# A change to a kernel

A Trainium2 kernel in raw Bass. Each change is traced through the code before it is run; then its result is given, and at the end why.

## The inputs

From the reference program:

~~~python
kernel_name = 'mk_xattn_ffn_d1_seqx_r4_12f050'
~~~

The reference program's inputs, by name, type and shape:

~~~text
x: float32 [8, 256, 512]
ctx_2048: float32 [8, 256, 512]
L0_xattn_time_decay: float32 [512]
L0_xattn_time_first: float32 [512]
L0_ffn_gate_kernel: float32 [512, 8]
L0_ffn_wi_0: float32 [8, 512, 512]
L0_ffn_wi_1: float32 [8, 512, 512]
L0_ffn_wo: float32 [8, 512, 512]
~~~

## The kernel

This version passes the check below. Parts that the changes do not touch are left out, as marked.

~~~python
from contextlib import ExitStack
import concourse.bass as bass
from concourse import mybir
P = 128
B, T, C = 8, 256, 512
NTOK = B * T
NT = NTOK // P
NC = C // P
GT = 4
NG = NT // GT
GW = GT * P
EX, M = 8, 512
# ... lines 13 to 15 left out
CT = 5
# ... lines 17 to 19 left out
JT = NT
OOB = NTOK
OV = max(n * min(JT - CT, JT) if 2 * n <= 4 else (2 * NTOK + n * (P - 1)) // P - CT * n
         for n in range(1, EX + 1) if n <= 2 or (2 * NTOK + n * (P - 1)) // P - CT * n > 0)
F32, F32R = mybir.dt.float32, mybir.dt.float32r
BF16, I32, U32 = mybir.dt.bfloat16, mybir.dt.int32, mybir.dt.uint32
ALU, ACT, AX = mybir.AluOpType, mybir.ActivationFunctionType, mybir.AxisListType
def build(nc, x, ctx, decay, first, gate, wi0, wi1, wo, out):
    weights = [w.rearrange("e (k p) m -> e p k m", p=P) for w in (wi0, wi1, wo)]
# ... lines 29 to 33 left out
    with ExitStack() as keep:
        def sb(name, shape, dt=F32, stack=keep):
            return stack.enter_context(nc.sbuf_tensor(name, shape, dt))
        def sem(name):
            return keep.enter_context(nc.semaphore(name))
        raw = sb("raw", [P, 3, NK, M])
# ... lines 40 to 47 stand in the diff
        acc = sb("acc", [P, CT, C])
        idx = sb("idx", [P, 2, CT], I32)
        tiles_over = sb("tiles_over", [P, 1], I32)
        over_expert = sb("over_expert", [P, OV], I32)
        over_column = sb("over_column", [P, OV], I32)
        over_iota = sb("over_iota", [P, OV])
# ... lines 54 to 65 stand in the diff
        decay_row = sa("decay_row", [P, NC, GW])
        f1 = sa("f1", [P, 2, GW])
        f2 = sa("f2", [P, 4, GW])
        vs = sa("vs", [P, 2, GW])
# ... lines 70 to 73 left out
        Y = sa("Y", [P, NC, GW])
        XN = sa("XN", [P, GT, C])
        XNT = sa("XNT", [P, 2, NC, P])
# ... lines 77 to 82 left out
        ve2 = sa("ve2", [P, GT]); q0 = sa("q0", [P, GT]); qa = sa("qa", [P, GT]); qb = sa("qb", [P, GT])
        qc = sa("qc", [P, GT]); rs2 = sa("rs2", [P, GT]); nm2 = sa("nm2", [P, GT]); lnv = sa("lnv", [P, NT]); lnv2 = sa("lnv2", [P, GT])
        td = sa("td", [P, NC]); tf = sa("tf", [P, NC]); etd = sa("etd", [P, NC]); dd = sa("dd", [P, NC])
        ub1 = sa("ub1", [P, NC]); ub2 = sa("ub2", [P, NC])
        gk = sa("gk", [P, NC, EX])
        iota8 = sa("iota8", [P, EX])
        tok = sa("tok", [P, NT], I32)
        lg = sa("lg", [P, GT, EX]); m8 = sa("m8", [P, GT, 8]); i8 = sa("i8", [P, GT, 8], U32)
        idxf = sa("idxf", [P, GT, 2]); dlt = sa("dlt", [P, GT]); e2 = sa("e2", [P, GT])
        e2p = sa("e2p", [P, GT]); p1 = sa("p1", [P, GT])
        oh = sa("oh", [P, GT, 2, EX]); ohr = sa("ohr", [P, GT, 2, EX])
        msk = sa("msk", [P, GT, EX], BF16)
# ... lines 95 to 102 stand in the diff
        def sbb(name, shape, dt=F32):
            return sb(name, shape, dt, phase_b)
# ... lines 105 to 114 left out
        def sc(name, shape, dt=F32):
            return sb(name, shape, dt, phase_c)
        o_idx = sc("o_idx", [P, 2], I32)
        o_x = sc("o_x", [P, C]); o_acc = sc("o_acc", [P, C]); o_xt = sc("o_xt", [P, NK, P])
# ... lines 119 to 126 stand in the diff
        blank_made = sem("blank_made"); table_blank = sem("table_blank")
        const_made = sem("const_made"); ident_made = sem("ident_made")
# ... lines 129 to 133 left out
        f2_made = sem("f2_made")
        vs_made = sem("vs_made")
# ... lines 136 to 145 left out
        x1_made = sem("x1_made")
# ... lines 147 to 149 left out
        ln2 = sem("ln2"); ln2_act = sem("ln2_act")
# ... lines 151 to 153 left out
        xnt_made = sem("xnt_made")
        gated = sem("gated")
        route = sem("route")
        mask_made = sem("mask_made"); delta_made = sem("delta_made"); e2_made = sem("e2_made")
        ranked = sem("ranked")
        ranks_read = sem("ranks_read")
        rows_made = sem("rows_made")
        rec_stored = sem("rec_stored")
        row_init = sem("row_init")
        totals_made = sem("totals_made")
# ... lines 164 to 178 left out
        fin_made = sem("fin_made")
        acc_loaded = [sem(f"acc_loaded{j}") for j in range(CT)]
        acc_stored = [sem(f"acc_stored{j}") for j in range(CT)]
        over_made = sem("over_made"); over_ready = sem("over_ready")
        o_w = sem("o_w"); o_copied = sem("o_copied"); o_xin = sem("o_xin"); o_ain = sem("o_ain")
        o_xturn = sem("o_xturn"); o_xtm = sem("o_xtm"); o_h01 = sem("o_h01"); o_sm = sem("o_sm")
        o_hm = sem("o_hm"); o_hturn = sem("o_hturn"); o_htm = sem("o_htm"); o_out = sem("o_out")
# ... lines 186 to 192 stand in the diff
        @block.sync
# ... lines 194 to 203 stand in the diff
            sp.dma_start(table.rearrange("(p n) w -> p n w", p=P), blank[:, :, :]).then_inc(table_blank, 16)
            for m in range(3):
                sp.dma_start(raw[:, m, :, :], weights[m][0]).then_inc(raw_loaded[m], 16)
            def store(b):
                for j in range(GT):
                    t = b * GT + j
                    sp.wait_ge(x1_made, t + 5)
                    sp.dma_start(out_rows[bass.ds(t * P, P), :], X[:, t, :]).then_inc(x1_stored, 16)
# ... lines 212 to 226 left out
            sp.wait_ge(rec_stored, 16 * 2 * GT * (NG + 1))
            sp.wait_ge(x1_stored, 16 * NT)
            sp.sem_inc(phase_a_done, 1)
            sp.dma_start(lists[:, 0:EX * JT, :].rearrange("p (e j) w -> p e (j w)", e=EX),
                         table.rearrange("(e p j) w -> p e (j w)", e=EX, p=P)).then_inc(lists_loaded, 16)
            sp.wait_ge(xh_made, FT)
            with sp.Fori(1, EX) as e:
                for m in range(3):
                    sp.wait_ge(wl_made, (e - 1) * 3 * NK + NK * (m + 1))
                    sp.dma_start(raw[:, m, :, :], weights[m][e]).then_inc(raw_loaded[m], 16)
            sp.wait_ge(over_ready, 1)
            over = sp.value_load(tiles_over[0:1, 0:1], min_val=0, max_val=OV)
            with sp.If(over > 0):
                with sp.Fori(0, OV) as k:
                    sp.wait_ge(o_fin, k + 1)
                    e = sp.value_load(over_expert[0:1, bass.ds(k, 1)], min_val=0, max_val=EX - 1)
                    for m in range(3):
                        sp.dma_start(raw[:, m, :, :], weights[m][e]).then_inc(o_w, 16)
        @block.gpsimd
        def _(pool):
# ... lines 247 to 255 left out
            pool.memset(before[:, :], 1.0).then_inc(const_made, 1)
            pool.memset(ones[:, :], 1.0)
            pool.memset(blank[:, :, 0], OOB).then_inc(blank_made, 1)
# ... lines 259 to 266 stand in the diff
            pool.iota(tok[:, :], [[P, NT]], base=0, channel_multiplier=1)
            pool.iota(over_iota[:, :], [[1, OV]], base=0, channel_multiplier=0, allow_small_or_imprecise_dtypes=True)
            pool.memset(ones8[:, :], 1.0)
            pool.iota(iota8[:, :], [[1, EX]], base=0, channel_multiplier=0, allow_small_or_imprecise_dtypes=True)
            pool.wait_ge(const_made, 1)
# ... lines 272 to 278 stand in the diff
                                            rec[:, j, c, :], None, bounds_check=last_entry,
                                            oob_is_err=False).then_inc(rec_stored, 16)
            last_entry, last_token = pool.to_reg(EX * NTOK - 1), pool.to_reg(NTOK - 1)
# ... lines 282 to 298 left out
            def group(s, stores, more):
                first_steps(s, 0)
                first_steps(s, 1)
                if stores:
                    pool.wait_ge(row_init, 2)
                    pool.wait_ge(rows_made, s)
                    apart(pool)
                    store_entries(range(0, 3))
# ... lines 307 to 330 stand in the diff
            def gather_x(p, i):
# ... lines 332 to 368 left out
                expert(p, 1, False)
            expert(EX // 2 - 1, 0, False)
            expert(EX // 2 - 1, 1, True)
            pool.wait_ge(over_ready, 1)
            over = pool.value_load(tiles_over[0:1, 0:1], min_val=0, max_val=OV)
            with pool.If(over > 0):
                with pool.Fori(0, OV) as k:
                    pool.wait_ge(o_fin, k + 1)
                    col = pool.value_load(over_column[0:1, bass.ds(k, 1)], min_val=0, max_val=EX * JT)
# ... lines 378 to 388 left out
                    pool.indirect_dma_start(out_rows, bass.IndirectOffsetOnAxis(ap=o_idx[:, 0:1], axis=0),
                                            o_r[:, :], None, bounds_check=last_token,
                                            oob_is_err=False).then_inc(o_sto, 16)
# ... lines 392 to 397 stand in the diff
            act.activation(etd[:, :], td[:, :], ACT.Exp).then_inc(decay_exp, 1)
            act.wait_ge(decay_exp, 1)
            act.activation(dd[:, :], etd[:, :], ACT.Exp, scale=-1.0).then_inc(decay_exp, 1)
            def first_inv_sqrt(start, log, v, n):
                act.wait_ge(ln1, n * (LN1_STEPS + 2) + 1)
                act.activation(log, v, ACT.Ln).then_inc(ln1_act, 1)
                act.wait_ge(ln1_act, n * 2 + 1)
                act.activation(start, log, ACT.Exp, scale=-0.5).then_inc(ln1_act, 1)
            def exponentials(s, c):
                un = s * NC + c
                act.wait_ge(k_turned, un + 1)
                act.wait_ge(b_scanned, un + 1)
                act.activation(f1[:, c % 2, :], bank[c % 2][:, :], ACT.Exp, bias=ub1[:, c:c + 1])
                act.wait_ge(y_made, un + 1)
                act.activation(f2[:, c, :], bank[c % 2][:, :], ACT.Exp, bias=ub2[:, c:c + 1]).then_inc(f2_made, 1)
                act.wait_ge(v_turned, un + 1)
                act.wait_ge(first_made, un + 1)
                act.activation(vs[:, c % 2, :], bank[2 + c % 2][:, :], ACT.Copy).then_inc(vs_made, 1)
            def inverse(s, c):
                un = s * NC + c
                fv = f2[:, c, :].rearrange("p (b t) -> p b t", t=T)[:, :, 1:T]
                act.wait_ge(den_made, un + 3)
                act.activation(fv, fv, ACT.Ln).then_inc(ln_made, 1)
                act.wait_ge(ln_made, un + 1)
                act.activation(fv, fv, ACT.Exp, scale=-1.0).then_inc(rden_made, 1)
            def normalise(g):
                for j in range(GT):
                    t = g * GT + j
                    act.activation(K[:, j, :], X[:, t, :], ACT.Identity, bias=nm1[:, bass.ds(t, 1)],
                                   scale=rs1[:, bass.ds(t, 1)]).then_inc(k_ready, 1)
            def normalised(b):
                act.wait_ge(xn_free, b + 1)
                act.wait_ge(ln2, (b + 1) * (LN1_STEPS + 2))
                for j in range(GT):
                    act.activation(XN[:, j, :], X[:, b * GT + j, :], ACT.Identity, bias=nm2[:, j:j + 1],
                                   scale=rs2[:, j:j + 1]).then_inc(xn_made, 1)
            def turned_norm(b, tiles):
                for j in tiles:
                    t = b * GT + j
                    act.wait_ge(xn_turned, t + 1)
# ... lines 438 to 494 stand in the diff
                r, j, tt = i // CT, i % CT, p * 2 * CT + i
                act.wait_ge(xg_turned, tt + 3)
                act.activation(xth[r][:, :, j * P:(j + 1) * P], bank[6 + i % 2].rearrange("p (k n) -> p k n", n=P),
# ... lines 498 to 536 left out
                expert(p, 1, False)
            expert(EX // 2 - 1, 0, False)
            expert(EX // 2 - 1, 1, True)
            act.wait_ge(over_ready, 1)
            over = act.value_load(tiles_over[0:1, 0:1], min_val=0, max_val=OV)
            with act.If(over > 0):
                with act.Fori(0, OV) as k:
                    act.wait_ge(o_xturn, k + 1)
                    act.activation(o_xt[:, :, :], bank[6].rearrange("p (k n) -> p k n", n=P), ACT.Copy).then_inc(o_xtm, 1)
                    act.wait_ge(o_h01, k + 1)
                    act.activation(o_s[:, :], bank[0][:, :], ACT.Silu).then_inc(o_sm, 1)
                    act.wait_ge(o_hturn, k + 1)
                    act.activation(o_ht[:, :, :], bank[7].rearrange("p (k n) -> p k n", n=P), ACT.Copy).then_inc(o_htm, 1)
        @block.vector
        def _(dve):
# ... lines 552 to 563 left out
            def ln1_stats(g):
                dve.wait_ge(x_loaded[g], 16)
                for t in range(g * GT, (g + 1) * GT):
                    dve.bn_stats(stat1[:, t, :], X[:, t, :]).then_inc(ln1_stat, 1)
            def ln1_sums(t0, t1, n):
                for t in range(t0, t1):
                    dve.wait_ge(ln1_stat, t + 1)
                    apart(dve)
                    ins = dve.bn_aggr(mv1[:, t, :], stat1[:, t, :])
                ins.then_inc(ln1_sum, 1)
                dve.wait_ge(ln1_sum, n + 1)
                dve.tensor_scalar(ve[:, t0:t1], mv1[:, t0:t1, 1], EPS, None, ALU.add).then_inc(ln1, 1)
            def ln1_finish(t0, t1, n):
                w = slice(t0, t1)
                dve.wait_ge(ln1_act, 2 * n + 2)
                dve.wait_ge(ln1, n * (LN1_STEPS + 2) + 1)
# ... lines 580 to 592 stand in the diff
            dve.wait_ge(dve_prologue, 3)
            dve.sem_inc(rows_made, 1)
            for g in range(1, NG):
                ln1_stats(g)
            def finish_y(s, c):
                un = s * NC + c
                yv, nv, rv = (z.rearrange("p (b t) -> p b t", t=T)[:, :, 1:T]
                              for z in (Y[:, c, :], g2[:, c % 2, :], f2[:, c, :]))
                dve.wait_ge(num_made, un + 1)
                dve.wait_ge(rden_made, un + 1)
                if c == 0:
                    dve.wait_ge(y_turned, s * GT + 1)
                dve.tensor_tensor(yv, nv, rv, ALU.mult).then_inc(y_made, 1)
            def scans(s, c):
                un, q = s * NC + c, c % 2
                dve.wait_ge(f2_made, un + 3)
                dve.wait_ge(vs_made, un + 3)
                dve.tensor_tensor(g1[:, q, :], f1[:, q, :], vs[:, q, :], ALU.mult).then_inc(g1_made, 1)
                dve.wait_ge(den_made, un + 1)
                dve.tensor_tensor_scan(st_b[:, q, 1:GW], decay_row[:, c, 0:GW - 1], f1[:, q, 0:GW - 1], 0.0,
                                       ALU.mult, ALU.add).then_inc(b_scanned, 1)
                dve.wait_ge(g1_made, un + 1)
                dve.tensor_tensor_scan(st_a[:, q, 1:GW], decay_row[:, c, 0:GW - 1], g1[:, q, 0:GW - 1], 0.0,
                                       ALU.mult, ALU.add).then_inc(a_scanned, 1)
            def numerator(s, c):
                un, q = s * NC + c, c % 2
                gv, av = (z.rearrange("p (b t) -> p b t", t=T)[:, :, 1:T] for z in (g2[:, q, :], st_a[:, q, :]))
                dve.wait_ge(g2_made, un + 1)
                dve.wait_ge(a_scanned, un + 1)
# ... lines 622 to 685 stand in the diff
                            apart(dve)
                            dve.bn_stats(stat2[:, i, :], X[:, b * GT + i, :]).then_inc(stat2_made, 1)
            def ln2_sums(b):
                for j in range(GT):
                    dve.wait_ge(stat2_made, b * GT + j + 1)
                    apart(dve)
                    ins = dve.bn_aggr(mv2[:, j, :], stat2[:, j, :])
                ins.then_inc(mv2_made, 1)
                dve.wait_ge(mv2_made, b + 1)
                dve.tensor_scalar(ve2[:, :], mv2[:, :, 1], EPS, None, ALU.add).then_inc(ln2, 1)
            def ln2_finish(b):
                dve.wait_ge(ln2_act, b * 2 + 2)
                dve.wait_ge(ln2, b * (LN1_STEPS + 2) + 1)
# ... lines 699 to 731 stand in the diff
            numerator(0, 0)
# ... lines 733 to 752 stand in the diff
                dve.wait_ge(xh_made, tt + 1)
                dve.tensor_tensor(xtl[r][:, :, j * P:(j + 1) * P], bank[6 + i % 2].rearrange("p (k n) -> p k n", n=P),
                                  xth[r][:, :, j * P:(j + 1) * P].bitcast(F32), ALU.subtract).then_inc(xl_made, 1)
# ... lines 756 to 802 left out
            with dve.Fori(0, EX // 2 - 1) as p:
                expert(p, 0, False)
# ... lines 805 to 836 stand in the diff
                    dve.wait_ge(o_sm, k + 1)
                    dve.wait_ge(o_h01, k + 1)
                    dve.wait_ge(o_copied, k * 3 + 3)
                    dve.tensor_tensor(o_h[:, :], bank[2][:, :], o_s[:, :], ALU.mult).then_inc(o_hm, 1)
# ... lines 841 to 845 left out
        def _(pe):
# ... lines 847 to 849 left out
            def turn_kv(s, c):
                un = s * NC + c
                ch = slice(c * P, (c + 1) * P)
                if c == 0:
                    pe.wait_ge(k_ready, s * GT + GT)
                pe.wait_ge(f2_made, un + 1)
                for j in range(GT):
                    ins = pe.transpose(bank[c % 2][:, j * P:(j + 1) * P], K[:, j, ch], ident[:, :])
                ins.then_inc(k_turned, 1)
                if c == 0:
                    pe.wait_ge(v_loaded, s * 16 + 16)
                pe.wait_ge(vs_made, un + 1)
# ... lines 862 to 876 stand in the diff
                t = b * GT + j
                pe.wait_ge(xn_made, t + 1)
                pe.wait_ge(xnt_made, t + 1)
                pe.wait_ge(x1_made, b * GT + GT + 4)
# ... lines 881 to 899 stand in the diff
                    turn_norm(b, 0)
                    turn_norm(b, 1)
                    router(b, 0)
# ... lines 903 to 926 stand in the diff
            def turn_x(p, i):
# ... lines 928 to 930 left out
                for c in range(NK):
                    ins = pe.transpose(bank[6 + i % 2][:, c * P:(c + 1) * P], xg[:, i % 2, c * P:(c + 1) * P],
                                       ident[:, :])
                ins.then_inc(xg_turned, 1)
            def split_product(dst, parts):
                terms = [t for lh_, ll_, rh_, rl_ in parts for t in ((lh_, rh_), (lh_, rl_), (ll_, rh_))]
                for i, (a, b_) in enumerate(terms):
                    ins = pe.matmul(dst, a, b_, start=(i == 0), stop=(i == len(terms) - 1))
# ... lines 939 to 977 left out
            with pe.Fori(0, EX // 2 - 1) as p:
                expert(p, 0, False)
                expert(p, 1, False)
            expert(EX // 2 - 1, 0, False)
            expert(EX // 2 - 1, 1, True)
            pe.wait_ge(fin_made, EX * CT + 2)
            pe.wait_ge(over_ready, 1)
            over = pe.value_load(tiles_over[0:1, 0:1], min_val=0, max_val=OV)
            with pe.If(over > 0):
                with pe.Fori(0, OV) as k:
                    pe.wait_ge(o_xin, k * 16 + 16)
                    for c in range(NK):
                        ins = pe.transpose(bank[6][:, c * P:(c + 1) * P], o_x[:, c * P:(c + 1) * P], ident[:, :])
                    ins.then_inc(o_xturn, 1)
                    pe.wait_ge(o_xtm, k + 1)
                    pe.wait_ge(o_w, k * 48 + 48)
                    for m in range(2):
                        for c in range(NK):
                            ins = pe.matmul(bank[2 * m][:, :], o_xt[:, c, :], raw[:, m, c, :],
# ... lines 997 to 1029 left out
~~~

## The check

Each version is built for the chip and then run in the instruction-level simulator with its race detector on. The run must end, and the outputs must be finite and agree with the reference within bounds. A version can fail by a data race, a semaphore race, a deadlock, NaN or inf, wrong values, a read of memory that it has not written, or a refusal by the build. The simulator fills memory that was never written with NaN and refuses most reads of bytes that still belong to an earlier tile.

## Change 1, to the kernel above

~~~diff
--- before.py
+++ after.py
@@ -40,8 +40,6 @@
         wh = [sb("wh0", [P, 3, NK, M], F32R), None]
         wl = [sb("wl0", [P, 3, NK, M], F32R), None]
         ident = sb("ident", [P, P])
-        before = sb("before", [P, P], BF16)
-        ones = sb("ones", [P, P], BF16)
         lists = sb("lists", [P, EX * JT + 1, 2], I32)
         totals = sb("totals", [P, EX])
         xg = sb("xg", [P, 2, C])
@@ -54,12 +52,14 @@
         ones8 = sb("ones8", [P, EX])
         cnt_b = sb("cnt_b", [P, EX], I32); cnt_t = sb("cnt_t", [P, EX], I32)
         cnt_f = sb("cnt_f", [P, EX]); extra = sb("extra", [P, EX]); extra_sum = sb("extra_sum", [P, EX])
-        past = sb("past", [P, OV, EX]); past_n = sb("past_n", [P, OV, EX])
+        past = sb("past", [P, OV, EX])
         past_experts = sb("past_experts", [P, OV]); past_tiles = sb("past_tiles", [P, OV])
         over_j = sb("over_j", [P, OV]); over_c = sb("over_c", [P, OV]); over_d = sb("over_d", [P, OV])
         phase_a = ExitStack()
         def sa(name, shape, dt=F32):
             return sb(name, shape, dt, phase_a)
+        before = sa("before", [P, P], BF16)
+        ones = sa("ones", [P, P], BF16)
         X = sa("X", [P, NT, C])
         K = sa("K", [P, GT, C])
         V = sa("V", [P, GT, C])
@@ -95,8 +95,8 @@
         cum = sa("cum", [P, GT + 1, EX], BF16)
         rk = sa("rk", [P, GT, 2]); rki = sa("rki", [P, GT, 2], I32); lo7 = sa("lo7", [P, GT, 2], I32)
         hi4 = sa("hi4", [P, GT, 2], I32); ebs = sa("ebs", [P, GT, 2], I32); lh = sa("lh", [P, GT, 2], I32)
-        row = sa("row", [P, GT, 2], I32)
-        rec = sa("rec", [P, GT, 2, 2], I32)
+        rows = [sa(f"rows{i}", [P, GT, 2], I32) for i in range(2)]
+        recs = [sa(f"recs{i}", [P, GT, 2, 2], I32) for i in range(2)]
         blank = sa("blank", [P, P, 2], I32)
         phase_a.close()
         phase_b = ExitStack()
@@ -119,8 +119,8 @@
         o_s = sc("o_s", [P, M]); o_h = sc("o_h", [P, M]); o_ht = sc("o_ht", [P, NK, P]); o_r = sc("o_r", [P, C])
         phase_c.close()
         bank = [keep.enter_context(nc.psum_tensor(f"bank{i}", [P, 512], F32)) for i in range(8)]
-        logits = bank[6][:, 0:GT * EX].rearrange("p (j e) -> p j e", e=EX)
-        ranks = bank[6][:, 64:64 + GT * EX].rearrange("p (j e) -> p j e", e=EX)
+        logits, ranks = ([bank[i][:, at:at + GT * EX].rearrange("p (j e) -> p j e", e=EX) for i in (6, 7)]
+                         for at in (0, 64))
         x_loaded = [sem(f"x_loaded{g}") for g in range(NG)]
         small_loaded = sem("small_loaded")
         v_loaded = sem("v_loaded")
@@ -186,7 +186,7 @@
         o_fin = sem("o_fin"); o_sto = sem("o_sto")
         waits_ended = sem("waits_ended")
         LN1_STEPS = 4
-        ROUTE_STEPS = 21
+        ROUTE_STEPS, ROUTE_STEPS_HALF = 21, 19
         def apart(engine):
             engine.sem_inc(waits_ended, 1)
         block = keep.enter_context(nc.Block())
@@ -194,10 +194,6 @@
         def _(sp):
             for g in range(NG):
                 sp.dma_start(X[:, g * GT:(g + 1) * GT, :], x_in[:, g * GT:(g + 1) * GT, :]).then_inc(x_loaded[g], 16)
-                if g == 0:
-                    sp.dma_start(td[:, :], decay).then_inc(small_loaded, 16)
-                    sp.dma_start(tf[:, :], first).then_inc(small_loaded, 16)
-                    sp.dma_start(gk[:, :, :], gate).then_inc(small_loaded, 16)
                 if g == 1:
                     sp.dma_start(V[:, :, :], v_in[:, 0:GT, :]).then_inc(v_loaded, 16)
             sp.wait_ge(blank_made, 2)
@@ -259,8 +255,8 @@
             pool.memset(blank[:, :, 1], 0).then_inc(blank_made, 1)
             pool.memset(lists[:, EX * JT, 0:1], OOB)
             pool.memset(lists[:, EX * JT, 1:2], 0)
-            pool.memset(row[:, :, :], EX * NTOK).then_inc(row_init, 1)
-            pool.memset(rec[:, :, :, :], 0).then_inc(row_init, 1)
+            pool.memset(rows[0][:, :, :], EX * NTOK).then_inc(row_init, 1)
+            pool.memset(recs[0][:, :, :, :], 0).then_inc(row_init, 1)
             pool.memset(cum[:, 0, :], 0.0)
             pool.memset(xg[:, :, :], 0.0).then_inc(b_cleared, 1)
             pool.memset(acc[:, :, :], 0.0).then_inc(b_cleared, 1)
@@ -272,7 +268,8 @@
             pool.affine_select(out=before[:, :], in_=before[:, :], compare_op=ALU.is_gt, fill=0.0, base=0,
                                pattern=[[1, P]], channel_multiplier=-1).then_inc(const_made, 1)
             pool.wait_ge(table_blank, 16)
-            def store_entries(n):
+            def store_entries(n, last=0):
+                row, rec = rows[last], recs[last]
                 for i in n:
                     j, c = i // 2, i % 2
                     pool.indirect_dma_start(table, bass.IndirectOffsetOnAxis(ap=row[:, j, c:c + 1], axis=0),
@@ -307,24 +304,29 @@
                 unit(s, 2)
                 first_steps(s, 2)
                 if stores:
-                    store_entries(range(3, 6))
+                    store_entries(range(3, 4))
                 unit(s, 3)
                 first_steps(s, 3)
                 if stores:
-                    store_entries(range(6, 2 * GT))
+                    store_entries(range(4, 6))
                 if more:
                     unit(s + 1, 0)
+                if stores:
+                    store_entries(range(6, 8))
+                if more:
                     unit(s + 1, 1)
+                if stores:
+                    store_entries(range(8, 2 * GT))
             unit(0, 0)
             unit(0, 1)
             group(0, False, True)
             with pool.Fori(1, NG - 1) as s:
                 group(s, True, True)
             group(NG - 1, True, False)
-            for g in (NG - 2, NG - 1):
-                pool.wait_ge(rows_made, g + 2)
+            for k, n, last in ((NG, range(2 * GT), 0), (NG + 1, range(GT), 1), (NG + 2, range(GT, 2 * GT), 1)):
+                pool.wait_ge(rows_made, k)
                 apart(pool)
-                store_entries(range(2 * GT))
+                store_entries(n, last)
             pool.wait_ge(b_cleared, 2)
             pool.wait_ge(lists_loaded, 16)
             lists_e = lists[:, 0:EX * JT, :].rearrange("p (e j) w -> p e j w", e=EX)
@@ -392,6 +394,9 @@
                     pool.wait_ge(o_sto, k * 16 + 16)
         @block.scalar
         def _(act):
+            act.dma_start(td[:, :], decay).then_inc(small_loaded, 16)
+            act.dma_start(tf[:, :], first).then_inc(small_loaded, 16)
+            act.dma_start(gk[:, :, :], gate).then_inc(small_loaded, 16)
             act.add_instruction(mybir.InstLoadActFuncSet(name=nc.get_next_instruction_name(),
                                                          act_func_set_id=EXP_LN_SET))
             act.wait_ge(small_loaded, 48)
@@ -438,57 +443,62 @@
                     act.wait_ge(gated, t + 1)
                     act.activation(XNT[:, j % 2, :, :], bank[4 + j % 2].rearrange("p (k n) -> p k n", n=P),
                                    ACT.Copy).then_inc(xnt_made, 1)
-            def group(s, front, back, more):
+            def ln2_start(b):
+                act.wait_ge(ln2, b * (LN1_STEPS + 2) + 1)
+                act.activation(lnv2[:, :], ve2[:, :], ACT.Ln).then_inc(ln2_act, 1)
+                act.wait_ge(ln2_act, b * 2 + 1)
+                act.activation(q0[:, :], lnv2[:, :], ACT.Exp, scale=-0.5).then_inc(ln2_act, 1)
+            def weights(k, w=slice(0, GT)):
+                act.wait_ge(delta_made, k + 1)
+                act.activation(e2[:, w], dlt[:, w], ACT.Exp).then_inc(e2_made, 1)
+            def group(s, back, more):
                 b = s - 1
-                if front:
-                    inverse(s, 0)
-                    inverse(s, 1)
-                    exponentials(s, 2)
+                inverse(s, 0)
+                inverse(s, 1)
+                exponentials(s, 2)
                 if not back:
                     act.wait_ge(ln1, 2 * (LN1_STEPS + 2))
                 if more:
                     act.wait_ge(k_turned, (s + 1) * NC)
                     normalise(s + 1)
                 if back:
-                    act.wait_ge(ln2, b * (LN1_STEPS + 2) + 1)
-                    act.activation(lnv2[:, :], ve2[:, :], ACT.Ln).then_inc(ln2_act, 1)
-                    act.wait_ge(ln2_act, b * 2 + 1)
-                    act.activation(q0[:, :], lnv2[:, :], ACT.Exp, scale=-0.5).then_inc(ln2_act, 1)
-                if front:
-                    exponentials(s, 3)
-                if front:
-                    inverse(s, 2)
+                    ln2_start(b)
+                exponentials(s, 3)
                 if back:
                     normalised(b)
+                inverse(s, 2)
                 if more:
                     exponentials(s + 1, 0)
                 if back:
                     turned_norm(b, (0, 1))
-                if front:
-                    inverse(s, 3)
+                inverse(s, 3)
                 if more:
                     exponentials(s + 1, 1)
                 if back:
                     turned_norm(b, (2, 3))
-                if back:
-                    act.wait_ge(delta_made, b + 1)
-                    act.activation(e2[:, :], dlt[:, :], ACT.Exp).then_inc(e2_made, 1)
+                if not more:
+                    ln2_start(s)
+                    normalised(s)
+                if back:
+                    weights(b)
             first_inv_sqrt(r0[:, 0:GT], lnv[:, 0:GT], ve[:, 0:GT], 0)
             act.wait_ge(ln1, LN1_STEPS + 2)
             normalise(0)
             exponentials(0, 0)
             exponentials(0, 1)
             first_inv_sqrt(r0[:, GT:NT], lnv[:, GT:NT], ve[:, GT:NT], 1)
-            group(0, True, False, True)
+            group(0, False, True)
             with act.Fori(1, NG - 1) as s:
-                group(s, True, True, True)
-            group(NG - 1, True, True, False)
-            group(NG, False, True, False)
+                group(s, True, True)
+            group(NG - 1, True, False)
+            turned_norm(NG - 1, range(GT))
+            weights(NG - 1, slice(0, GT // 2))
+            weights(NG, slice(GT // 2, GT))
             for n in range(3 * NK):
                 if n % NK == 0:
                     act.wait_ge(raw_loaded[n // NK], 16)
                 act.activation(wh[0][:, n // NK, n % NK, :], raw[:, n // NK, n % NK, :], ACT.Copy).then_inc(wh_made, 1)
-            act.wait_ge(e2_made, NG)
+            act.wait_ge(e2_made, NG + 1)
             act.sem_inc(phase_a_done, 1)
             act.wait_ge(phase_a_done, 4)
             def x_high(p, i):
@@ -580,13 +590,13 @@
                 inv_sqrt(ve[:, w], r0[:, w], na[:, w], nb[:, w], ncf[:, w], rs1[:, w], ln1,
                          n * (LN1_STEPS + 2) + 1, NT)
                 dve.scalar_tensor_tensor(nm1[:, w], mv1[:, w, 0], -1.0, rs1[:, w], ALU.mult, ALU.mult).then_inc(ln1, 1)
-            ln1_stats(0)
-            ln1_sums(0, GT, 0)
             dve.wait_ge(decay_exp, 2)
             dve.wait_ge(dve_prologue, 1)
             for c in range(NC):
                 last = dve.tensor_scalar(decay_row[:, c, :], decay_row[:, c, :], dd[:, c:c + 1], None, ALU.mult)
             last.then_inc(dve_prologue, 1)
+            ln1_stats(0)
+            ln1_sums(0, GT, 0)
             ln1_finish(0, GT, 0)
             dve.wait_ge(dve_prologue, 2)
             dve.memset(decay_row[:, :, T:T + 1], 0.0).then_inc(dve_prologue, 1)
@@ -622,64 +632,70 @@
                 dve.tensor_tensor(gv, gv, av, ALU.add).then_inc(num_made, 1)
             def w_low(h, l, r):
                 return dve.tensor_tensor(l, r, h.bitcast(F32), ALU.subtract)
-            def routing(s):
+            def routing(g, tiles=range(GT), k=None, last=0):
                 n = [0]
+                k = g if k is None else k
+                base = k * ROUTE_STEPS if k is g or k < NG else (NG - 1) * ROUTE_STEPS + ROUTE_STEPS_HALF
+                row, rec = rows[last], recs[last]
+                w, nt = slice(tiles.start, tiles.stop), len(tiles)
                 def step(ins):
                     n[0] += 1
                     ins.then_inc(route, 1)
-                    dve.wait_ge(route, s * ROUTE_STEPS + n[0])
-                dve.wait_ge(gated, s * GT + GT + 2)
-                dve.wait_ge(rec_stored, (s + 1) * 16 * 2 * GT)
-                step(dve.tensor_copy(lg[:, :, :], logits))
+                    dve.wait_ge(route, base + n[0])
+                dve.wait_ge(gated, g * GT + tiles.stop + 2)
+                if not last:
+                    dve.wait_ge(rec_stored, (g + 1) * 16 * 2 * GT)
+                step(dve.tensor_copy(lg[:, w, :], logits[last][:, w, :]))
                 apart(dve)
-                for j in range(GT):
+                for j in tiles:
                     ins = dve.max(m8[:, j, :], lg[:, j, :])
                 step(ins)
                 apart(dve)
-                for j in range(GT):
+                for j in tiles:
                     ins = dve.max_index(i8[:, j, :], m8[:, j, :], lg[:, j, :])
                 step(ins)
-                dve.tensor_tensor(dlt[:, :], m8[:, :, 1], m8[:, :, 0], ALU.subtract).then_inc(delta_made, 1)
-                step(dve.tensor_copy(idxf[:, :, :], i8[:, :, 0:2]))
-                step(dve.tensor_tensor(oh[:, :, :, :],
-                                       iota8[:, None, None, :].to_broadcast([P, GT, 2, EX]),
-                                       idxf[:, :, :, None].to_broadcast([P, GT, 2, EX]), ALU.is_equal))
-                step(dve.tensor_tensor(msk[:, :, :], oh[:, :, 0, :], oh[:, :, 1, :], ALU.add))
-                for j in range(GT):
+                dve.tensor_tensor(dlt[:, w], m8[:, w, 1], m8[:, w, 0], ALU.subtract).then_inc(delta_made, 1)
+                step(dve.tensor_copy(idxf[:, w, :], i8[:, w, 0:2]))
+                step(dve.tensor_tensor(oh[:, w, :, :],
+                                       iota8[:, None, None, :].to_broadcast([P, nt, 2, EX]),
+                                       idxf[:, w, :, None].to_broadcast([P, nt, 2, EX]), ALU.is_equal))
+                step(dve.tensor_tensor(msk[:, w, :], oh[:, w, 0, :], oh[:, w, 1, :], ALU.add))
+                for j in tiles:
                     ins = dve.tensor_tensor(cum[:, j + 1, :], cum[:, j, :], msk[:, j, :], ALU.add)
-                    if j < GT - 1:
+                    if j < tiles.stop - 1:
                         step(ins)
                 ins.then_inc(mask_made, 1)
-                step(dve.tensor_scalar(ebs[:, :, :], i8[:, :, 0:2].bitcast(I32), NTOK.bit_length() - 1, None,
+                step(dve.tensor_scalar(ebs[:, w, :], i8[:, w, 0:2].bitcast(I32), NTOK.bit_length() - 1, None,
                                        ALU.logical_shift_left))
-                dve.wait_ge(e2_made, s + 1)
-                step(dve.tensor_scalar(e2p[:, :], e2[:, :], 1.0, None, ALU.add))
-                step(dve.reciprocal(p1[:, :], e2p[:, :]))
+                dve.wait_ge(e2_made, k + 1)
+                step(dve.tensor_scalar(e2p[:, w], e2[:, w], 1.0, None, ALU.add))
+                step(dve.reciprocal(p1[:, w], e2p[:, w]))
                 recf = rec.bitcast(F32)
-                step(dve.tensor_copy(recf[:, :, 0, 1], p1[:, :]))
-                step(dve.tensor_tensor(recf[:, :, 1, 1], p1[:, :], e2[:, :], ALU.mult))
+                step(dve.tensor_copy(recf[:, w, 0, 1], p1[:, w]))
+                step(dve.tensor_tensor(recf[:, w, 1, 1], p1[:, w], e2[:, w], ALU.mult))
                 for q in range(2):
-                    ins = dve.tensor_copy(rec[:, :, q, 0], tok[:, bass.ds(s * GT, GT)])
+                    ins = dve.tensor_copy(rec[:, w, q, 0], tok[:, bass.ds(g * GT + tiles.start, nt)])
                 step(ins)
-                dve.wait_ge(ranked, s + 1)
-                step(dve.tensor_tensor(ohr[:, :, :, :], oh[:, :, :, :],
-                                       ranks[:, :, None, :].to_broadcast([P, GT, 2, EX]), ALU.mult))
-                dve.tensor_copy(cum[:, 0, :], cum[:, GT, :]).then_inc(ranks_read, 1)
-                step(dve.tensor_reduce(rk[:, :, :], ohr[:, :, :, :], AX.X, ALU.add))
-                step(dve.tensor_copy(rki[:, :, :], rk[:, :, :]))
-                step(dve.tensor_scalar(lo7[:, :, :], rki[:, :, :], P - 1, JT.bit_length() - 1,
+                dve.wait_ge(ranked, k + 1)
+                step(dve.tensor_tensor(ohr[:, w, :, :], oh[:, w, :, :],
+                                       ranks[last][:, w, None, :].to_broadcast([P, nt, 2, EX]), ALU.mult))
+                if tiles.stop == GT:
+                    dve.tensor_copy(cum[:, 0, :], cum[:, GT, :]).then_inc(ranks_read, 1)
+                step(dve.tensor_reduce(rk[:, w, :], ohr[:, w, :, :], AX.X, ALU.add))
+                step(dve.tensor_copy(rki[:, w, :], rk[:, w, :]))
+                step(dve.tensor_scalar(lo7[:, w, :], rki[:, w, :], P - 1, JT.bit_length() - 1,
                                        ALU.bitwise_and, ALU.logical_shift_left))
-                step(dve.tensor_scalar(hi4[:, :, :], rki[:, :, :], P.bit_length() - 1, None,
+                step(dve.tensor_scalar(hi4[:, w, :], rki[:, w, :], P.bit_length() - 1, None,
                                        ALU.logical_shift_right))
-                step(dve.tensor_tensor(lh[:, :, :], lo7[:, :, :], hi4[:, :, :], ALU.bitwise_or))
-                dve.tensor_tensor(row[:, :, :], lh[:, :, :], ebs[:, :, :], ALU.bitwise_or).then_inc(rows_made, 1)
-                assert n[0] == ROUTE_STEPS, n[0]
+                step(dve.tensor_tensor(lh[:, w, :], lo7[:, w, :], hi4[:, w, :], ALU.bitwise_or))
+                dve.tensor_tensor(row[:, w, :], lh[:, w, :], ebs[:, w, :], ALU.bitwise_or).then_inc(rows_made, 1)
+                assert n[0] == (ROUTE_STEPS if nt == GT else ROUTE_STEPS_HALF), n[0]
             dve.wait_ge(const_made, 2)
-            def residual(b, tiles):
+            def residual(b, tiles, first_bank=4):
                 for j in tiles:
                     t = b * GT + j
                     dve.wait_ge(y_turned, t + 2)
-                    dve.tensor_tensor(X[:, t, :], X[:, t, :], bank[4 + j][:, :], ALU.add).then_inc(x1_made, 1)
+                    dve.tensor_tensor(X[:, t, :], X[:, t, :], bank[first_bank + j][:, :], ALU.add).then_inc(x1_made, 1)
                     if j % 2:
                         for i in (j - 1, j):
                             dve.wait_ge(x1_made, b * GT + i + 5)
@@ -699,33 +715,33 @@
                 inv_sqrt(ve2[:, :], q0[:, :], qa[:, :], qb[:, :], qc[:, :], rs2[:, :], ln2,
                          b * (LN1_STEPS + 2) + 1, GT)
                 dve.scalar_tensor_tensor(nm2[:, :], mv2[:, :, 0], -1.0, rs2[:, :], ALU.mult, ALU.mult).then_inc(ln2, 1)
-            def group(s, front, back, more):
+            def group(s, back, more):
                 b = s - 1
                 if back:
                     residual(b, (0, 1))
-                if front:
-                    finish_y(s, 0)
-                    numerator(s, 1)
+                finish_y(s, 0)
+                numerator(s, 1)
                 if back:
                     residual(b, (2, 3))
                     ln2_sums(b)
-                if front:
-                    scans(s, 2)
-                    finish_y(s, 1)
-                    numerator(s, 2)
+                finish_y(s, 1)
                 if back:
                     ln2_finish(b)
-                if front:
-                    scans(s, 3)
-                    finish_y(s, 2)
-                    numerator(s, 3)
+                scans(s, 2)
+                numerator(s, 2)
+                scans(s, 3)
+                finish_y(s, 2)
+                numerator(s, 3)
                 if more:
                     scans(s + 1, 0)
-                if front:
-                    finish_y(s, 3)
+                finish_y(s, 3)
                 if more:
                     numerator(s + 1, 0)
                     scans(s + 1, 1)
+                else:
+                    residual(s, range(GT), 0)
+                    ln2_sums(s)
+                    ln2_finish(s)
                 if back:
                     routing(b)
             scans(0, 0)
@@ -733,20 +749,47 @@
             scans(0, 1)
             ln1_sums(GT, NT, 1)
             ln1_finish(GT, NT, 1)
-            group(0, True, False, True)
+            group(0, False, True)
             with dve.Fori(1, NG - 1) as s:
-                group(s, True, True, True)
-            group(NG - 1, True, True, False)
-            group(NG, False, True, False)
-            dve.wait_ge(rows_made, NG + 1)
+                group(s, True, True)
+            group(NG - 1, True, False)
+            routing(NG - 1, range(0, GT // 2), NG - 1, 1)
+            routing(NG - 1, range(GT // 2, GT), NG, 1)
+            dve.wait_ge(rows_made, NG + 2)
             dve.wait_ge(totals_made, 1)
-            dve.tensor_copy(totals[:, :], bank[6][:, 128:128 + EX]).then_inc(over_made, 1)
+            dve.tensor_copy(totals[:, :], bank[7][:, 128:128 + EX]).then_inc(over_made, 1)
             dve.wait_ge(over_made, 1)
             dve.sem_inc(phase_a_done, 1)
             for n in range(3 * NK):
                 m, k = n // NK, n % NK
                 dve.wait_ge(wh_made, n + 1)
                 w_low(wh[0][:, m, k, :], wl[0][:, m, k, :], raw[:, m, k, :]).then_inc(wl_made, 1)
+            n = [1]
+            def step(ins):
+                n[0] += 1
+                ins.then_inc(over_made, 1)
+                dve.wait_ge(over_made, n[0])
+            step(dve.tensor_scalar(cnt_f[:, :], totals[:, :], float(P - 1), None, ALU.add))
+            step(dve.tensor_copy(cnt_b[:, :], cnt_f[:, :]))
+            step(dve.tensor_scalar(cnt_t[:, :], cnt_b[:, :], P.bit_length() - 1, None, ALU.logical_shift_right))
+            step(dve.tensor_copy(cnt_f[:, :], cnt_t[:, :]))
+            step(dve.tensor_scalar(extra[:, :], cnt_f[:, :], -float(CT), 0.0, ALU.add, ALU.max))
+            step(dve.tensor_tensor_scan(extra_sum[:, :], ones8[:, :], extra[:, :], 0.0, ALU.mult, ALU.add))
+            step(dve.tensor_copy(tiles_over[:, :], extra_sum[:, EX - 1:EX]))
+            step(dve.tensor_tensor(past[:, :, :], over_iota[:, :, None].to_broadcast([P, OV, EX]),
+                                   extra_sum[:, None, :].to_broadcast([P, OV, EX]), ALU.is_ge))
+            step(dve.tensor_reduce(past_experts[:, :], past[:, :, :], AX.X, ALU.add))
+            step(dve.tensor_tensor(past[:, :, :], past[:, :, :],
+                                   extra[:, None, :].to_broadcast([P, OV, EX]), ALU.mult))
+            step(dve.tensor_reduce(past_tiles[:, :], past[:, :, :], AX.X, ALU.add))
+            step(dve.tensor_tensor(over_j[:, :], over_iota[:, :], past_tiles[:, :], ALU.subtract))
+            step(dve.scalar_tensor_tensor(over_c[:, :], past_experts[:, :], float(JT), over_j[:, :],
+                                          ALU.mult, ALU.add))
+            step(dve.tensor_scalar(over_d[:, :], over_c[:, :], float(CT), float(EX * JT), ALU.add, ALU.min))
+            step(dve.tensor_copy(over_column[:, :], over_d[:, :]))
+            step(dve.tensor_scalar(over_j[:, :], past_experts[:, :], float(EX - 1), None, ALU.min))
+            step(dve.tensor_copy(over_expert[:, :], over_j[:, :]))
+            dve.sem_inc(over_ready, 1)
             dve.wait_ge(phase_a_done, 4)
             def x_low(p, i):
                 r, j, tt = i // CT, i % CT, p * 2 * CT + i
@@ -805,32 +848,6 @@
                 expert(p, 1, False)
             expert(EX // 2 - 1, 0, False)
             expert(EX // 2 - 1, 1, True)
-            n = [1]
-            def step(ins):
-                n[0] += 1
-                ins.then_inc(over_made, 1)
-                dve.wait_ge(over_made, n[0])
-            step(dve.tensor_scalar(cnt_f[:, :], totals[:, :], float(P - 1), None, ALU.add))
-            step(dve.tensor_copy(cnt_b[:, :], cnt_f[:, :]))
-            step(dve.tensor_scalar(cnt_t[:, :], cnt_b[:, :], P.bit_length() - 1, None, ALU.logical_shift_right))
-            step(dve.tensor_copy(cnt_f[:, :], cnt_t[:, :]))
-            step(dve.tensor_scalar(extra[:, :], cnt_f[:, :], -float(CT), 0.0, ALU.add, ALU.max))
-            step(dve.tensor_tensor_scan(extra_sum[:, :], ones8[:, :], extra[:, :], 0.0, ALU.mult, ALU.add))
-            step(dve.tensor_copy(tiles_over[:, :], extra_sum[:, EX - 1:EX]))
-            step(dve.tensor_tensor(past[:, :, :], over_iota[:, :, None].to_broadcast([P, OV, EX]),
-                                   extra_sum[:, None, :].to_broadcast([P, OV, EX]), ALU.is_ge))
-            step(dve.tensor_tensor(past_n[:, :, :], past[:, :, :],
-                                   extra[:, None, :].to_broadcast([P, OV, EX]), ALU.mult))
-            step(dve.tensor_reduce(past_experts[:, :], past[:, :, :], AX.X, ALU.add))
-            step(dve.tensor_reduce(past_tiles[:, :], past_n[:, :, :], AX.X, ALU.add))
-            step(dve.tensor_tensor(over_j[:, :], over_iota[:, :], past_tiles[:, :], ALU.subtract))
-            step(dve.scalar_tensor_tensor(over_c[:, :], past_experts[:, :], float(JT), over_j[:, :],
-                                          ALU.mult, ALU.add))
-            step(dve.tensor_scalar(over_d[:, :], over_c[:, :], float(CT), float(EX * JT), ALU.add, ALU.min))
-            step(dve.tensor_copy(over_column[:, :], over_d[:, :]))
-            step(dve.tensor_scalar(over_j[:, :], past_experts[:, :], float(EX - 1), None, ALU.min))
-            step(dve.tensor_copy(over_expert[:, :], over_j[:, :]))
-            dve.sem_inc(over_ready, 1)
             over = dve.value_load(tiles_over[0:1, 0:1], min_val=0, max_val=OV)
             with dve.If(over > 0):
                 with dve.Fori(0, OV) as k:
@@ -862,15 +879,19 @@
                 for j in range(GT):
                     ins = pe.transpose(bank[2 + c % 2][:, j * P:(j + 1) * P], V[:, j, ch], ident[:, :])
                 ins.then_inc(v_turned, 1)
-            def turn_y(b):
+            def turn_y(b, first_bank=4):
                 pe.wait_ge(y_made, b * NC + NC + 4)
                 pe.wait_ge(first_made, b * NC + NC + 2)
-                pe.wait_ge(xnt_made, b * GT + 2)
-                pe.wait_ge(ranks_read, b + 1)
+                if first_bank == 4:
+                    pe.wait_ge(xnt_made, b * GT + 2)
+                    pe.wait_ge(ranks_read, b + 1)
+                    pe.wait_ge(x1_made, b * GT + GT)
+                else:
+                    pe.wait_ge(f2_made, NG * NC + 2)
+                    pe.wait_ge(vs_made, NG * NC + 2)
                 for j in range(GT):
-                    pe.wait_ge(x1_made, b * GT + j + 1)
                     for c in range(NC):
-                        ins = pe.transpose(bank[4 + j][:, c * P:(c + 1) * P], Y[:, c, j * P:(j + 1) * P],
+                        ins = pe.transpose(bank[first_bank + j][:, c * P:(c + 1) * P], Y[:, c, j * P:(j + 1) * P],
                                            ident[:, :])
                     ins.then_inc(y_turned, 1)
             def turn_norm(b, j):
@@ -881,19 +902,24 @@
                 for c in range(NC):
                     ins = pe.transpose(bank[4 + j % 2][:, c * P:(c + 1) * P], XN[:, j, c * P:(c + 1) * P], ident[:, :])
                 ins.then_inc(xn_turned, 1)
-            def router(b, j):
+            def router(b, j, last=0):
                 pe.wait_ge(xnt_made, b * GT + j + 3)
+                if j == 0 and not last:
+                    pe.wait_ge(ranks_read, b + 1)
                 for c in range(NC):
-                    ins = pe.matmul(logits[:, j, :], XNT[:, j % 2, c, :], gk[:, c, :],
+                    ins = pe.matmul(logits[last][:, j, :], XNT[:, j % 2, c, :], gk[:, c, :],
                                     start=(c == 0), stop=(c == NC - 1))
                 ins.then_inc(gated, 1)
-            def group(s, front, back, more):
+            def rank(k, w=slice(0, GT), last=0):
+                pe.wait_ge(mask_made, k + 1)
+                pe.matmul(ranks[last][:, w, :], before[:, :], msk[:, w, :], start=True, stop=False)
+                pe.matmul(ranks[last][:, w, :], ones[:, :], cum[:, w, :], start=False, stop=True).then_inc(ranked, 1)
+            def group(s, back, more):
                 b = s - 1
                 if back:
                     turn_y(b)
-                if front:
-                    turn_kv(s, 2)
-                    turn_kv(s, 3)
+                turn_kv(s, 2)
+                turn_kv(s, 3)
                 if more:
                     turn_kv(s + 1, 0)
                 if back:
@@ -903,24 +929,30 @@
                     router(b, 1)
                 if more:
                     turn_kv(s + 1, 1)
+                if not more:
+                    turn_y(s, 0)
                 if back:
                     turn_norm(b, 2)
                     turn_norm(b, 3)
                     router(b, 2)
                     router(b, 3)
                 if back:
-                    pe.wait_ge(mask_made, b + 1)
-                    pe.matmul(ranks, before[:, :], msk[:, :, :], start=True, stop=False)
-                    pe.matmul(ranks, ones[:, :], cum[:, 0:GT, :], start=False, stop=True).then_inc(ranked, 1)
+                    rank(b)
             turn_kv(0, 0)
             turn_kv(0, 1)
-            group(0, True, False, True)
+            group(0, False, True)
             with pe.Fori(1, NG - 1) as s:
-                group(s, True, True, True)
-            group(NG - 1, True, True, False)
-            group(NG, False, True, False)
+                group(s, True, True)
+            group(NG - 1, True, False)
+            turn_norm(NG - 1, 0)
+            for j in range(GT):
+                if j + 1 < GT:
+                    turn_norm(NG - 1, j + 1)
+                router(NG - 1, j, 1)
+            rank(NG - 1, slice(0, GT // 2), 1)
+            rank(NG, slice(GT // 2, GT), 1)
             pe.wait_ge(ranks_read, NG + 1)
-            pe.matmul(bank[6][:, 128:128 + EX], ones[:, :], cum[:, 0, :], start=True, stop=True).then_inc(totals_made, 1)
+            pe.matmul(bank[7][:, 128:128 + EX], ones[:, :], cum[:, 0, :], start=True, stop=True).then_inc(totals_made, 1)
             pe.wait_ge(totals_made, 1)
             pe.sem_inc(phase_a_done, 1)
             pe.wait_ge(over_made, 1)
~~~

### Trace

1. Hunks in order.
 - `before`, `ones` go from `keep` to `phase_a`; `past_n` is removed.
 - `row`/`rec` become `rows[2]`/`recs[2]`.
 - `logits`, `ranks` become lists: index 0 in bank 6, index 1 in bank 7, columns 0:32 and 64:96.
 - `ROUTE_STEPS_HALF` = 19 is added.
 - The `td`, `tf`, `gk` loads go from sync to scalar.
 - Pool: memsets of `rows[0]`, `recs[0]`; `store_entries(n, last)` in new portions; three final store batches.
 - Scalar: `ln2_start`, `weights`; group NG gives way to an inlined tail with two half-group `weights`.
 - Vector: prologue reordered; `routing` takes tiles; `residual` takes `first_bank`; overflow arithmetic moves before `phase_a_done`.
 - Tensor: `turn_y(s, 0)` uses banks 0..3; `router` and `rank` take `last`; the tail is interleaved; totals go to bank 7.

2. Space. `before` and `ones` (256 B each per partition) leave `keep`, `past_n` disappears, and the second row and record tiles add 32 + 64 B. Growth is negligible. The last printed use of `ones` is the totals matmul, followed by `pe.wait_ge(totals_made, 1)` and then `pe.sem_inc(phase_a_done, 1)`, so phase B cannot overwrite it early.

3. Are the small loads legal and ordered? Scalar issues three plain DMAs on HWDGE, which the Trainium skill allows. `act.wait_ge(small_loaded, 48)` needs all three full increments. The consumers' waits on other engines stand in omitted lines; the total remains 48.

4. Route counts. A full routing has lg, max, max_index, idxf, oh, msk (6), cum (3), ebs, e2p, p1, two rec, tok, ohr, rk, rki, lo7, hi4, lh: 21. With two tiles cum contributes 1, giving 19. Bases: routing(2) at 42 ends at 63; the first half starts at 3*21 = 63 and ends at 82; the second starts at 63+19 = 82. The assertions hold.

5. Stores. `rows_made` starts at 1; routing(0), (1), (2) give 2, 3, 4, and the halves 5 and 6. Pool waits for 4, 5, 6. `range(GT)` gives i = 0..3, hence j = 0, 1 with both c; the rest gives j = 2, 3. `rec_stored`: three in-group batches of 128, then 128 + 64 + 64 = 640, equal to sync's 16*2*4*5. `range(8, 2 * GT)` is empty. `rows[1]`/`recs[1]` need no initial fill: each half writes its own slice before its `rows_made`, disjoint from the slice being stored.

6. Does group 3 deadlock? PE `turn_y(3, 0)` waits `y_made` 20, so DVE `finish_y(3, 3)`, so ACT `inverse(3, 3)`. ACT passes `turned_norm(2, (0, 1))` first, fed by PE turn_norm(2,0), (2,1) issued before `turn_y(3, 0)`. PE then proceeds to turn_norm(2,2), (2,3), which feed `turned_norm(2, (2, 3))`. DVE residual(3) gets `y_turned`, `ln2_sums(3)` raises `ln2` to 19, and ACT `ln2_start(3)` raises `ln2_act` to 8 for `ln2_finish(3)`. Then `normalised(3)` gets `ln2` 24 and `weights(2)` gets delta from routing(2). No cycle appears. `xn_free` is raised in omitted lines.

7. Does the reordered middle group (s = 1, b = 0) block? `ln2_finish(0)` now precedes `scans(1, 2)`. ACT `ln2_start(0)` follows exponentials(1,2), whose `b_scanned` is 7: `b_scanned` for unit 4 is supplied by `scans(1, 0)` in the previous group if the initial count is 2. `normalise(2)` wants `k_turned` 8, from turn_kv(1,3), needing `f2_made` 8, unit 5, already done. It does not wait on `scans(1, 2)`. Closed.

8. Banks 0..3 in `turn_y(3, 0)`: K banks are read by ACT for f1 and f2, V banks for vs. The waits `f2_made` 18 and `vs_made` 18 cover all 16 units plus the initial 2. residual(3) then reads bank j after `y_turned` t+2 while PE writes bank j+1 at most. Closed.

9. `rs2`/`nm2` reuse: `ln2_finish(3)` overwrites them after `ln2_act` 8, which ACT raises after `normalised(2)` in its strict FIFO. Closed.

10. Half-group cum and msk. The first half writes cum[1], cum[2] and `mask_made` 4; rank(3) reads msk 0:2 and cum 0:2. The second half writes cum[3], cum[4]; `mask_made` 5 releases rank(4) on 2:4. cum[0] is rewritten only after `ranked` 5. `ranks_read` reaches 5 as the totals matmul demands. Closed. Tail `delta_made` 4, 5 and `e2_made` 4, 5 match `e2_made, NG + 1`.

11. Who touches bank 7 in the tail? PE runs `turn_norm(NG - 1, j + 1)` and `router(NG - 1, j, 1)`. All four routers write `logits[1][:, j, :]`, all bank 7, all 128 partitions. DVE's first half waits `dve.wait_ge(gated, g * GT + tiles.stop + 2)` = 12+2+2 = 16. With initial count 2, that is met when tile 13 (j = 1) is routed. DVE then runs `tensor_copy(lg[:, w, :], logits[last][:, w, :])` on bank 7, columns 0:16.

12. Can router(3, 2) write bank 7 at that time? Its waits are `xnt_made` 17 (ACT turned tile 14), plus those of turn_norm(3,3): `xn_made` 16, `xnt_made` 16, `x1_made` 20. ACT's turned_norm for tile 14 waits `gated` 15 and `xn_turned` 15. None of them waits on the DVE copy. The next PE wait on DVE progress is `mask_made` 4 in rank(NG - 1), after router(3, 3). So reads of columns 0:16 and writes of columns 16:32 of one bank are unordered.

13. Does timing or disjointness save it? The Trainium skill's PSUM page says TensorE writing and VectorE reading one bank and quadrant collide even at disjoint columns, and orders must be by bank. ACT starts these tiles only after routing(2)'s delta, while DVE still has about a dozen small dependent steps of routing(2). PE meanwhile receives a tile per ACT copy, so the overlap is plausible but not forced. The former routing waited for the full group (`GT + 2`) and had no such overlap.

14. Remaining places. The second-half read waits `gated` 18, and PE is then held at `mask_made` 5. The totals write in bank 7 follows `ranks_read` 5, after the last ranks read. Routing(2)'s reads lie in bank 6 while PE writes bank 7. These are clean.

15. Overflow arithmetic: its tensors are in `keep`; the reduce into `past_experts` finishes by `step` before `past` is overwritten in place. `over_iota` and `ones8` are written by Pool before the second `const_made`, on which DVE waits.

16. Weighing: counts, space and deadlock checks close. The open fault found here is the DVE read of bank 7 for tiles 12, 13 against PE's routers for tiles 14, 15. It is unordered in the code, though an actual overlap depends on timing. The forecast is a PSUM bank conflict reported as a race.

Verdict before the run: it fails with a data race (chance of passing: 37 in 100).

### Result

The version failed with a data race.

~~~text
PsumBankConflict: PSUM bank conflict (core 0): DVE READ(bank7) and the earlier PE WRITE(bank7) both use PSUM bank 7, partitions 0-31, and nothing orders them: the earlier instruction is PE instruction #322 and engine DVE is only synchronized with PE instructions through #314.
Prior Instruction I-3461 :  PE Matmult out=[dt.float32@bank7_set+16:[[512, 128], [1, 8]]] in=[dt.float32@gk_set+24:[[32, 128], [1, 8]], dt.float32@XNT_set+384:[[1024, 128], [1, 128]]] start_tensor_calc=False stop_tensor_calc=True tile_size=(128, 128) tile_position=(0, 0)  update:S[gated]++1
Current Instruction I-2284 : DVE TensorCopy wait:S[gated]>=16 out=[dt.float32@lg_set:[[32, 128], [1, 16]]] in=[dt.float32@bank7_set:[[512, 128], [1, 16]]]  update:S[route]++1
~~~

## Trying a fix

Steps 11 and 12 found it: the copy waiting `gated` >= 16 reads bank 7, while PE instruction #322, the tile 14 router at `bank7_set+16`, lies past #314. The first half must await all four routers, `gated` 18; this keeps the half routings.

~~~diff
--- before.py
+++ after.py
@@ -643,5 +643,5 @@
                     ins.then_inc(route, 1)
                     dve.wait_ge(route, base + n[0])
-                dve.wait_ge(gated, g * GT + tiles.stop + 2)
+                dve.wait_ge(gated, g * GT + GT + 2)
                 if not last:
                     dve.wait_ge(rec_stored, (g + 1) * 16 * 2 * GT)
~~~

At 18 every tail router has finished and PE stands at `mask_made` 4, which follows the copy. The second half reads its logits after `ranked` 4, and PE is then held at `mask_made` 5. No router waits on the first half, so no cycle arises; full routings keep their count. The first ranks matmul clears written-bits in bank 7 but leaves the unread logits. A later fault in phase B, hidden so far, is the main risk. Chance of passing: 86 in 100.

The patched version passed the check.

The pass confirms that waiting for `gated` 18 orders the first-half copy after all four tail routers; the version was not run on a chip. It cures the fault but gives up that half's overlap with the last two routers. The cause's "must await all four routers" is too strong: separate banks for the halves, with their reuse ordered, would also do. The half routings remain.

## Why change 1 failed

The Trainium skill's PSUM page gives the rule: TensorE and VectorE must not be in one bank and quadrant together, even at disjoint columns. Before the change, `routing` waited for the whole group's routers before it copied any logits, so no router of that group was left to write the bank. A chip would be harmed whenever the two accesses overlap, with an error and possibly wrong data; no chip was run.

The trace in hindsight. The forecast of a failure was right. Steps 11 and 12 decided it, down to `router(3, 2)` as the writer, and the result settles that the pair is unordered.

Step 8 is false in "while PE writes bank j+1 at most": in `turn_y(s, 0)` no `x1_made` wait stands in the loop, so PE may run on to any later bank up to 3. It still never returns to bank j there.

Step 13's "about a dozen small dependent steps" holds, though `delta_made` alone would leave 21 - 3 = 18 steps of routing(2). ACT's copy of tile 12 also waits `xn_turned`, which PE raises only after `rank(2)` has passed `mask_made`, and 21 - 9 = 12 steps follow that. The finding does not rest on it.

Steps 7 and 11 take starting counts from left-out lines; the message's #314 fits the 2 of step 11. Step 6 leaves `xn_free` open; the patched version ran to its end, so that wait was met.

To carry over. When a wait for a whole group is split so that a consumer starts at half, check which PSUM bank the producer still writes for the other half. Disjoint columns of one bank and quadrant do not separate TensorE from VectorE; another bank, another quadrant or a wait that orders the two does.
